# A change to a kernel

A Trainium2 kernel in raw Bass. Each change is traced through the code before it is run; then its result is given, and at the end why.

## The inputs

From the reference program:

~~~python
kernel_name = 'mk_early_fusion_d2_tok_img256_r4_790c99'
~~~

The reference program's inputs, by name, type and shape:

~~~text
x: float32 [64, 64, 64, 4]
txt: float32 [64, 32, 64]
L0_tok_W: float32 [128, 4]
L0_tok_b: float32 [128]
L0_attn_Win: float32 [64, 64]
L0_attn_bin_: float32 [64]
L0_attn_Wout: float32 [64, 64]
L0_attn_bout: float32 [64]
L0_attn_A: float32 [4, 64, 64]
L0_attn_Bm: float32 [4, 64, 64]
L0_attn_Cm: float32 [4, 64, 64]
L0_attn_Dm: float32 [4, 64, 64]
L0_ffn_gate_w: float32 [64, 16]
L0_ffn_gate_b: float32 [16]
L0_ffn_w1: float32 [16, 64, 128]
L0_ffn_b1: float32 [16, 128]
L0_ffn_w2: float32 [16, 128, 64]
L0_ffn_b2: float32 [16, 64]
L0_ffn_gamma: float32 [64]
L0_ffn_beta: float32 [64]
L1_attn_Wq: float32 [64, 512]
L1_attn_bq: float32 [512]
L1_attn_Wk: float32 [64, 512]
L1_attn_bk: float32 [512]
L1_attn_Wv: float32 [64, 512]
L1_attn_bv: float32 [512]
L1_attn_Wu: float32 [512, 64]
L1_attn_bu: float32 [64]
L1_ffn_U_i: float32 [64, 64]
L1_ffn_V_i: float32 [64, 64]
L1_ffn_b_i: float32 [64]
L1_ffn_U_f: float32 [64, 64]
L1_ffn_V_f: float32 [64, 64]
L1_ffn_b_f: float32 [64]
L1_ffn_U_c: float32 [64, 64]
L1_ffn_V_c: float32 [64, 64]
L1_ffn_b_c: float32 [64]
L1_ffn_U_o: float32 [64, 64]
L1_ffn_V_o: float32 [64, 64]
L1_ffn_b_o: float32 [64]
~~~

## The kernel

This version passes the check below. Parts that the changes do not touch are left out, as marked.

~~~python
from contextlib import ExitStack
import concourse.bass as bass
from concourse import mybir
F32 = mybir.dt.float32
F32R = mybir.dt.float32r
BF16 = mybir.dt.bfloat16
ALU = mybir.AluOpType
ACT = mybir.ActivationFunctionType
AX_X = mybir.AxisListType.X
def early_fusion(nc, x, txt, tok_W, tok_b, Win, bin_, Wout, bout, A, Bm, Cm, Dm,
                 gate_w, gate_b, w1, b1, w2, b2, gamma, beta,
                 Wq, bq, Wk, bk, Wv, bv, Wu, bu,
                 U_i, V_i, b_i, U_c, V_c, b_c, U_o, V_o, b_o, out):
    NB, TX, D, NF = x.shape
    TT = txt.shape[1]
    T = TX + TT
    NM = T // 2
    NK = NM // 2
    TOK = T * NB
    L = A.shape[0]
    HD = tok_W.shape[0]
    E, _, F = w1.shape
    NH = Wq.shape[1] // D
    NP = NH // 2
# ... lines 25 to 27 left out
    NC = NM // CH
    KC = 4
    NJ = NK // KC
    QM = 4
    NQ = NM // QM
    GB = 4
# ... lines 34 to 36 left out
    with ExitStack() as ctx:
        def sb(name, shape, dt=F32):
            return ctx.enter_context(nc.sbuf_tensor(name, shape, dt))
# ... lines 40 to 42 left out
        X = sb("X", [128, NM, D])
        UT = sb("UT", [128, NK, 2, D])
        UF = sb("UF", [128, NK, 128])
        Y1 = sb("Y1", [128, NM * D])
        Y2 = sb("Y2", [128, NM * D])
        XC = sb("XC", [128, NM * D])
        BIG = sb("BIG", [128, 32 * D * NF])
        XS = sb("XS", [128, TOK], F32R)
        ident = sb("ident", [128, 128])
        identb = sb("identb", [128, 128], BF16)
# ... lines 53 to 67 left out
        WQKh = sb("WQKh", [128, 2, NH * D], F32R)
        WQKl = sb("WQKl", [128, 2, NH * D], F32R)
        WB = sb("WB", [128, L, WBW + 1])
        scr = sb("scr", [128, 1])
# ... lines 72 to 81 stand in the diff
        w2s = sb("w2s", [F, E, D])
# ... lines 83 to 89 stand in the diff
        XSg = sb("XSg", [128, 2, GB, T], F32R)
        mask = sb("mask", [T, NP, T], BF16)
        valid = sb("valid", [T, 1])
        Wvs = sb("Wvs", [D, NH * D])
# ... lines 94 to 99 left out
        am = sb("am", [T, 4, 4, NH])
# ... lines 101 to 104 left out
        sems = {}
        def S(name):
            if name not in sems:
# ... lines 108 to 116 stand in the diff
        Rb = Y2[:, 0:2048].rearrange("p (a c) -> p a c", a=4)
        Hb = XC[:, 0:2048].rearrange("p (a c) -> p a c", a=4)
        XF = BIG[0:D + 1, 0:TOK]
        CW = 1024
        Xcen, Xsqr, Xnrm = [t[:, 0:512].rearrange("p (m d) -> p m d", d=D) for t in (XC, Y2, Y1)]
        AO = BIG[:, 0:TOK]
        QK = [t.rearrange("p (a c) -> p a c", a=2 * NP) for t in (UT[:, :, :, :].rearrange("p k h d -> p (k h d)"),
                                                                  UF[:, :, :].rearrange("p k c -> p (k c)"))]
        Pb = Y1[0:T, 0:4 * NH * T].rearrange("p (n a h j) -> p n a h j", n=4, a=2, h=NP)
        XT = XC[0:T, NP * GB * T:NP * GB * T + 2 * GB * D].rearrange("p (n b d) -> p n b d", n=2, b=GB)
        PT = Y2[0:T, 0:2 * NH * T].rearrange("p (n a c) -> p n a c", n=2, a=2)
# ... lines 128 to 137 left out
        Ynrm = Y1[:, 1024:1536].rearrange("p (m d) -> p m d", d=D)
# ... lines 139 to 187 left out
        def ln_pool(pool, p, dst, order=range(NC)):
            for i, c in enumerate(order):
# ... lines 190 to 194 left out
                pool.tensor_tensor(dst(c), XC[:, c * 512:c * 512 + 512].rearrange("p (a d) -> p a d", d=D),
                                   st[:, 3, sc].unsqueeze(2).to_broadcast([128, CH, D]), ALU.mult).then_inc(S("ln_o"), 1)
# ... lines 197 to 200 left out
        def ln_part(r):
            return slice(r * CH, (r + 1) * CH)
# ... lines 203 to 208 left out
        def bank4(b):
            return PS[:, b, :].rearrange("p (k c) -> p k c", k=KC)
        def grant(eng, name, n):
            for _ in range(n):
# ... lines 213 to 218 stand in the diff
                if c >= 2:
                    pe.wait_ge(S("xs_l"), 2 * (c - 1))
                for k in range(4):
                    last = pe.transpose(PS[:, 4 + c % 2, k * 128:k * 128 + 128],
                                        X[:, c * CH + 2 * k:c * CH + 2 * k + 2, :].rearrange("p m d -> p (m d)"), ident[:, :])
                last.then_inc(S("xs_tp"), 1)
                if c:
                    after(c - 1)
            after(NC - 1)
        def xs_act(act, after):
# ... lines 229 to 247 stand in the diff
        def att_loop(eng, step):
            for k in range(8):
                step(0, k, first=True)
            with eng.Fori(1, NB // 8 - 1) as i:
                for k in range(8):
                    step(i, k)
            for k in range(8):
                step(NB // 8 - 1, k, last=True)
            for k in range(DRAIN):
                step(NB // 8, k, drain=True)
        block = ctx.enter_context(nc.Block())
        @block.sync
        def _(sp):
            sp.dma_start(wtok[:, 0:NF], tok_W).then_inc(S("ld_tok"), 16)
            sp.dma_start(wtok[:, NF:NF + 1], tok_b.rearrange("(p a) -> p a", a=1)).then_inc(S("ld_tok"), 16)
            xv = x.rearrange("b (m s) i f -> s b m (i f)", s=2)
            for c in XFOLD:
                for s in range(2):
                    sp.dma_start(Xr[64 * s:64 * s + 64, c * CH:(c + 1) * CH, :],
                                 xv[s, :, c * CH:(c + 1) * CH, :]).then_inc(S("ld_x%d" % c), 16)
            tv = txt.rearrange("b (m s) d -> s b m d", s=2)
            for s in range(2):
                sp.dma_start(H[64 * s:64 * s + 64, TX // 2:NM, :], tv[s]).then_inc(S("ld_txt"), 16)
            sp.wait_ge(S("bds0"), 1)
            for s in range(2):
                r = slice(64 * s, 64 * s + 64)
                sp.dma_start(bds[r, 0, r], Win).then_inc(S("ld_bd"), 16)
                sp.dma_start(bds[r, 1:L + 1, r], Dm.rearrange("l o i -> o l i")).then_inc(S("ld_bd"), 16)
                sp.dma_start(bds[r, L + 1, r], Wout).then_inc(S("ld_bd"), 16)
# ... lines 277 to 283 stand in the diff
                sp.dma_start(WQs[64 * s:64 * s + 64, 1, :], Wk).then_inc(S("ld_w1"), 16)
            sp.dma_start(b1s[:, :], b1).then_inc(S("ld_moe"), 16)
            sp.dma_start(w2s[:, :, :], w2.rearrange("e f h -> f e h")).then_inc(S("ld_moe"), 16)
            for g in range(3):
                sp.dma_start(b2f[E * g:E * g + E, 0, :], b2).then_inc(S("ld_moe"), 16)
            for k in range(2):
                sp.dma_start(bqk[:, k, :], (bq, bk)[k].rearrange("(c p) -> p c", p=128), allow_slow_non_contiguous=True).then_inc(S("ld_at"), 16)
            sp.dma_start(bvs[:, :], bv.rearrange("(c p) -> p c", p=128), allow_slow_non_contiguous=True).then_inc(S("ld_at"), 16)
            sp.dma_start(bus[0:D, 0:1], bu.rearrange("(p a) -> p a", a=1)).then_inc(S("ld_at"), 16)
            sp.dma_start(Wvs[:, :], Wv).then_inc(S("ld_at"), 16)
            sp.dma_start(Wus[:, :, :], Wu.rearrange("(c p) o -> p c o", p=128)).then_inc(S("ld_at"), 16)
            for dst, lo, hi in ((UIO, (U_i, b_i), (U_o, b_o)), (UG, (U_c, b_c), None), (VIO, (V_i, None), (V_o, None)),
                                (VG, (V_c, None), None)):
                for h, (w, b) in enumerate((lo, hi) if hi else (lo,)):
                    sp.dma_start(dst[0:D, 64 * h:64 * h + 64], w).then_inc(S("ld_ls"), 16)
                    if b is not None:
                        sp.dma_start(dst[D:D + 1, 64 * h:64 * h + 64], b.rearrange("(a n) -> a n", a=1)).then_inc(S("ld_ls"), 16)
            for t, v, n in ((gbr, gate_b, E), (gam, gamma, D), (bet, beta, D)):
                sp.dma_start(t[:, :], v.rearrange("(a n) -> a n", a=1).to_broadcast([128, n])).then_inc(S("ld_moe"), 16)
            ov = out.rearrange("b (m s) d -> s b m d", s=2)
            with sp.Fori(0, T // 4) as i:
                sp.wait_ge(S("l_out"), 2 * i + 2)
                for h in range(2):
                    sp.dma_start(ov[h, :, bass.ds(2 * i, 2), :], X[64 * h:64 * h + 64, bass.ds(2 * i, 2), :]).then_inc(S("st"), 16)
            sp.wait_ge(S("st"), 16 * 2 * (T // 4))
        @block.gpsimd
        def _(pool):
            done = {}
            def seq(ins, name):
                done[name] = done.get(name, 0) + 1
                ins.then_inc(S(name), 1)
                pool.wait_ge(S(name), done[name])
            seq(pool.memset(bds[:, :, :], 0.0), "bds0")
            seq(pool.memset(ident[:, :], 0.0), "id0")
            seq(pool.affine_select(out=ident[:, :], in_=ident[:, :], compare_op=ALU.not_equal, fill=1.0,
                               base=0, pattern=[[-1, 128]], channel_multiplier=1), "ident")
            seq(pool.memset(o128[:, :], 1.0 / HD), "cst")
            seq(pool.memset(cD[:, :], 1.0 / D), "cst")
            seq(pool.memset(mhalf[:, :], -0.5), "cst")
            seq(pool.memset(WB[:, :, :], 0.0), "cst")
            seq(pool.memset(lnab[:, :, 0], 1.0 / D), "cst")
            seq(pool.memset(lnab[:, :, 1], EPS), "cst")
            seq(pool.memset(lnab[:, L - 1, 0:1], (1.0 + EPS) / D), "cst")
            seq(pool.memset(lnab[:, L - 1, 1:2], EPS * EPS), "cst")
# ... lines 328 to 335 stand in the diff
                               pattern=[[0, NP], [-1, T]], channel_multiplier=1), "mask")
            seq(pool.affine_select(out=valid[:, :], in_=valid[:, :], compare_op=ALU.is_gt, fill=0.0, base=0,
                               pattern=[[0, 1]], channel_multiplier=1), "mask")
# ... lines 339 to 348 stand in the diff
                seq(pool.tensor_scalar(t, t, f, None, ALU.mult), "wsc")
            pool.wait_ge(S("ld_moe"), 16 * 8)
            seq(pool.memset(b2p[:, :, D:2 * D], 0.0), "b2z")
            for i in range(3):
                seq(pool.tensor_copy(b2p[:, i, 0:D], b2f[:, i % 2, :]), "b2c")
                if i < 2:
                    seq(pool.tensor_tensor(b2f[:, (i + 1) % 2, :], b2f[:, i % 2, :], b2p[:, i, 0:D], ALU.subtract), "b2c")
            pool.wait_ge(S("ln_c"), NC)
            pool.wait_ge(S("ld_bd"), 16 * 8)
            pool.tensor_tensor(H[:, :, :], H[:, :, :], boutr[:, :].unsqueeze(1).to_broadcast([128, NM, D]), ALU.add).then_inc(S("hb"), 1)
            with pool.Fori(0, L) as l:
# ... lines 360 to 363 left out
            pool.tensor_tensor(H[:, :, :], H[:, :, :], bet[:, :].unsqueeze(1).to_broadcast([128, NM, D]), ALU.add).then_inc(S("hb"), 1)
# ... lines 365 to 367 left out
            with pool.Fori(0, NC - 1) as j:
                for r, dst in ((0, Ygam), (1, Ynrm)):
                    power(j, r)
                    pool.wait_ge(S("ln_r"), ln_no(j, r))
                    pool.tensor_tensor(dst, Ycen[:, r, :, :], st[:, 3, ln_part(r)].unsqueeze(2).to_broadcast([128, CH, D]),
                                       ALU.mult).then_inc(S("ln_o"), 1)
                    if r == 0:
                        pool.wait_ge(S("ln_o"), ln_no(j, r))
                        pool.tensor_tensor(dst, dst, gam[:, :].unsqueeze(1).to_broadcast([128, CH, D]), ALU.mult).then_inc(S("f_g"), 1)
# ... lines 377 to 379 left out
            def step(i, k, first=False, last=False, drain=False):
# ... lines 381 to 404 left out
        def _(act):
# ... lines 406 to 415 left out
            for i, c in enumerate(XFOLD):
                act.wait_ge(S("ld_x%d" % c), 32)
                act.activation(H[:, c * CH:(c + 1) * CH, :].rearrange("p m d -> p (m d)"), xcol(c, 0), ACT.Identity,
                               bias=wm[:, NF:NF + 1], scale=wm[:, 0:1]).then_inc(S("tok0"), 1)
# ... lines 420 to 427 left out
            with act.Fori(0, L) as l:
                act.activation(scr[:, :], mhalf[:, 0:1], ACT.Gelu)
                for w in range(NJ + 3):
                    if w < NJ:
# ... lines 432 to 435 left out
                        for a in range(2 * KC):
                            last = act.activation(Y2[:, sl][:, a * D:(a + 1) * D], PS[:, w % 3, a * D:(a + 1) * D], ACT.Gelu,
                                                bias=Cc[:, w * KC + a // 2, a % 2:a % 2 + 1])
# ... lines 439 to 444 left out
                    if 0 <= w - 3 < NJ:
                        j = w - 3
                        act.wait_ge(S("s_tp"), l * NJ + NJ + j + 1)
                        act.activation(UF[:, j * KC:(j + 1) * KC, :], bank4(4 + j % 2), ACT.Copy).then_inc(S("s_uf"), 1)
            ln_act(act, 1)
            def gates_exp(p):
                m = slice(*GPART[p])
                act.wait_ge(S("gchain"), gates_done(p, GEXP))
                act.activation(gs[:, 4, m], gs[:, 3, m], ACT.Exp).then_inc(S("g_exp"), 1)
            xs_act(act, lambda c: gates_exp(0) if c == 4 else None)
            act.wait_ge(S("p_wvt"), 1)
# ... lines 456 to 462 stand in the diff
                act.wait_ge(S("ln_c"), ln_no(j, r))
                act.activation(Ysqr[:, r, :, :], Ycen[:, r, :, :], ACT.Square).then_inc(S("ln_q"), 1)
# ... lines 465 to 496 stand in the diff
                hi_part(NC - 1, a)
            def q_evac(g, par, tile, bank):
                sc, bi = (D ** -0.5, bqk[:, 0, tile:tile + 1]) if tile < NP else (1.0, bqk[:, 1, tile - NP:tile - NP + 1])
                act.wait_ge(S("a_q"), 2 * NP * g + tile + 1)
                act.activation(QK[par][:, tile, :], PS[:, bank, 0:GB * T], ACT.Identity, bias=bi, scale=sc).then_inc(S("q_ev"), 1)
            def step(i, k, first=False, last=False, drain=False):
                B, g, bb = 8 * i + k, 2 * i + k // 4, k % 4
                nextq = not drain and not (last and k >= 4)
                if (bb == 0 and not first) or (drain and k == 3):
# ... lines 506 to 508 left out
                    ps = PS[:, 1, 0:GB * T].rearrange("p (b t) -> p b t", b=GB)
                    act.activation(o[:, :, 1:T], ps[:, :, 1:T], ACT.Identity, bias=bus[:, 1:2]).then_inc(S("o_ev"), 1)
                    act.activation(o[:, :, 0:1], ps[:, :, 0:1], ACT.Identity, bias=bus[:, 0:1]).then_inc(S("o_ev"), 1)
                if bb == 1 and not drain:
# ... lines 513 to 515 left out
                    act.activation(XT[:, (k // 4) % 2, :, :], PS[0:T, 1, 0:GB * D].rearrange("p (b d) -> p b d", d=D), ACT.Copy).then_inc(S("xt_ev"), 1)
# ... lines 517 to 575 left out
        def _(dve):
# ... lines 577 to 591 left out
            for i, c in enumerate(XFOLD):
                dve.wait_ge(S("tok0"), i + 1)
                hc = H[:, c * CH:(c + 1) * CH, :].rearrange("p m d -> p (m d)")
                for f in range(1, NF):
                    if f > 1:
                        dve.wait_ge(S("tokf"), (NF - 1) * i + f - 1)
                    dve.scalar_tensor_tensor(hc, xcol(c, f), wm[:, f:f + 1], hc, ALU.mult, ALU.add).then_inc(S("tokf"), 1)
                krylov(i)
            def ready(c):
                if c in XFOLD:
                    dve.wait_ge(S("tokf"), (NF - 1) * (XFOLD.index(c) + 1))
# ... lines 603 to 614 left out
            for j in range(NJ):
                dve.wait_ge(S("w_mm"), j + 1)
                dve.tensor_tensor(ssm_cols(UT, j).rearrange("p (a d) -> p a d", d=D),
                                  PS[:, j % 3, :].rearrange("p (a d) -> p a d", d=D),
# ... lines 619 to 630 stand in the diff
                for s in range(2):
                    dve.tensor_copy(Cc[64 * s:64 * s + 64, :, :], cps[:, :, :, s]).then_inc(S("s_cc"), 1)
                dve.wait_ge(S("s_cc"), 2 * l + 2)
                def back(j):
                    n = l * NJ + j + 1
                    sj = slice(j * KC * 2, (j + 1) * KC * 2)
                    dve.wait_ge(S("s_q"), n)
                    dve.tensor_reduce(st[:, 2, sj], Y2[:, j * 512:j * 512 + 512].rearrange("p (a d) -> p a d", d=D),
                                      AX_X, ALU.add).then_inc(S("s_v0"), 1)
                    dve.wait_ge(S("s_v0"), n)
                    dve.tensor_scalar(st[:, 2, sj], st[:, 2, sj], lnab[:, bass.ds(l, 1), 0], lnab[:, bass.ds(l, 1), 1],
                                      ALU.mult, ALU.add).then_inc(S("s_v"), 1)
                for j in range(NJ):
# ... lines 644 to 648 left out
                    dve.tensor_tensor(y, Y2[:, j * 512:j * 512 + 512], ssm_cols(UT, j), ALU.add).then_inc(S("s_y"), 1)
# ... lines 650 to 652 left out
                    dve.tensor_reduce(st[:, 0, sj], y3, AX_X, ALU.add).then_inc(S("s_s"), 1)
                    dve.wait_ge(S("s_s"), n)
                    dve.scalar_tensor_tensor(XC[:, j * 512:j * 512 + 512].rearrange("p (a d) -> p a d", d=D),
                                             st[:, 0, sj].unsqueeze(2).to_broadcast([128, KC * 2, D]), -1.0 / D, y3,
                                             ALU.mult, ALU.add).then_inc(S("s_c"), 1)
                back(NJ - 1)
            dve.wait_ge(S("hb"), 1)
            for j in range(NJ):
                dve.wait_ge(S("o_mm"), j + 1)
                hv = view_km(H)[:, j * KC:(j + 1) * KC, :, :]
                dve.tensor_tensor(hv, PS[:, j % 3, :].rearrange("p (k h d) -> p k h d", h=2, d=D), hv, ALU.add).then_inc(S("o_h"), 1)
            ln_dve(dve, 1, H, lambda c: dve.wait_ge(S("o_h"), 2 * (c % (NC // 2)) + 2))
            def gate(p, k):
                a, b = GPART[p]
                n = b - a
                def tile(i):
                    return Y1[:, NM * E * i:NM * E * (i + 1)].rearrange("p (m e) -> p m e", e=E)[:, a:b, :]
                def stat(i):
                    return gs[:, i, a:b]
                def spread(i):
# ... lines 673 to 679 stand in the diff
                elif k == GEXP:
                    dve.wait_ge(S("g_exp"), p + 1)
# ... lines 682 to 718 stand in the diff
                op.then_inc(S("gchain"), 1)
            def first_gates(c):
                if c == 1:
# ... lines 722 to 732 stand in the diff
            dve.tensor_tensor(bus[0:D, 1:2], PS[0:D, 6, NP * D:NP * D + 1], bus[0:D, 0:1], ALU.add).then_inc(S("NPt"), 1)
            def settle(j, k):
                def step(*ks):
# ... lines 736 to 742 stand in the diff
                        dve.tensor_tensor(y, ps, y, ALU.add).then_inc(S("mo_y"), 1)
                    else:
                        dve.wait_ge(S("mo_tp"), 2 * j + q + 1)
                        dve.tensor_tensor(y, ps, X[:, bass.ds(j * CH + q * QM, QM), :], ALU.add).then_inc(S("mo_y"), 1)
                if step(8):
                    dve.wait_ge(S("f_g"), j + 1)
                    h = H[:, bass.ds(j * CH, CH), :]
                    dve.tensor_tensor(h, h, Ygam, ALU.add).then_inc(S("f_h"), 1)
                    dve.wait_ge(S("f_h"), j + 1)
                r = 0 if k < 8 else 1
                src = H[:, bass.ds(j * CH, CH), :] if r else Ysum
                if step(4, 9):
                    if not r:
                        dve.wait_ge(S("mo_y"), 4 * j + 4)
                    dve.tensor_reduce(st[:, 0, ln_part(r)], src, AX_X, ALU.add).then_inc(S("ln_s"), 1)
                if step(5, 10):
                    dve.wait_ge(S("ln_s"), ln_no(j, r))
                    dve.scalar_tensor_tensor(Ycen[:, r, :, :], st[:, 0, ln_part(r)].unsqueeze(2).to_broadcast([128, CH, D]), -1.0 / D,
                                             src, ALU.mult, ALU.add).then_inc(S("ln_c"), 1)
                if step(6, 11):
                    dve.wait_ge(S("ln_q"), ln_no(j, r))
                    dve.tensor_reduce(st[:, 2, ln_part(r)], Ysqr[:, r, :, :], AX_X, ALU.add).then_inc(S("ln_v0"), 1)
                if step(7, 12):
                    dve.wait_ge(S("ln_v0"), ln_no(j, r))
                    dve.tensor_scalar(st[:, 2, ln_part(r)], st[:, 2, ln_part(r)], 1.0 / D, EPS, ALU.mult, ALU.add).then_inc(S("ln_v"), 1)
# ... lines 768 to 776 stand in the diff
                        n = i * 2 * E + qq * E + e
                        dve.wait_ge(S("m_r"), n + 5)
                        dve.wait_ge(S("m_g"), n + 1)
                        dve.wait_ge(S("m_d"), n + 1)
# ... lines 781 to 796 stand in the diff
                    dst = (Ygam, Ynrm)[r]
                    dve.wait_ge(S("ln_r"), ln_no(NC - 1, r))
                    dve.tensor_tensor(dst, Ycen[:, r, :, :], st[:, 3, ln_part(r)].unsqueeze(2).to_broadcast([128, CH, D]),
                                      ALU.mult).then_inc(S("ln_o"), 1)
                    if r == 0:
                        dve.wait_ge(S("ln_o"), ln_no(NC - 1, r))
                        dve.tensor_tensor(dst, dst, gam[:, :].unsqueeze(1).to_broadcast([128, CH, D]), ALU.mult).then_inc(S("f_g"), 1)
            xsb = XS[:, :].rearrange("p (t b) -> p b t", b=NB)
            def step(i, k, first=False, last=False, drain=False):
                B, g, bb = 8 * i + k, 2 * i + k // 4, k % 4
                gp = (k // 4) % 2
                if bb == 2 and not drain and not last:
                    dve.wait_ge(S("a_q"), 2 * NP * g + 2 * NP)
                    dve.wait_ge(S("a_xt"), g + 1)
                    dve.tensor_copy(XSg[:, gp, :, :], xsb[:, bass.ds(GB * g + 2 * GB, GB), :]).then_inc(S("a_st"), 1)
                if has(1, k, first, drain):
                    s1 = am[:, (k - 1) % 4, :, :]
                    dve.wait_ge(S("a_e"), B)
                    dve.tensor_reduce(s1[:, 1, :], Pb[:, (k - 1) % 4, :, :, :].rearrange("p a h j -> p (a h) j"),
                                      AX_X, ALU.add).then_inc(S("a_sm"), 1)
                    dve.wait_ge(S("a_sm"), B)
                    dve.reciprocal(s1[:, 2, :], s1[:, 1, :]).then_inc(S("a_rc"), 1)
                    dve.wait_ge(S("a_rc"), B)
                    dve.tensor_scalar(s1[:, 3, :], s1[:, 2, :], valid[:, 0:1], None, ALU.mult).then_inc(S("a_rv"), 1)
                if drain:
                    return
                ps = PS[0:T, 2 + 2 * (k % 2):4 + 2 * (k % 2), 0:NP * T].rearrange("p a (h j) -> p a h j", h=NP)
# ... lines 824 to 837 left out
            def att_residual(c):
                for a in range(2):
                    for q in (2 * c, 2 * c + 1):
                        ps = PS[:, 4 + q % 4, :].rearrange("p (m a d) -> p m a d", a=2, d=D)
# ... lines 842 to 905 left out
        def _(pe):
# ... lines 907 to 1023 left out
            for j in range(NJ):
# ... lines 1025 to 1028 left out
                    pe.wait_ge(S("o_h"), j - 2)
                for k in range(KC):
                    last = pe.matmul(PS[:, j % 3, k * 128:k * 128 + 128], UF[:, j * KC + k, :], bdt[:, L + 1, :], start=True, stop=True)
# ... lines 1032 to 1043 stand in the diff
            for c in range(NP):
                last = pe.transpose(PS[:, 7, c * D:(c + 1) * D], Wvs[:, c * 128:(c + 1) * 128], ident[0:D, 0:D])
            last.then_inc(S("p_wvt"), 1)
            pe.wait_ge(S("WvT"), 1)
            for c in range(NP):
                for a in range(2):
                    r = slice(64 * a, 64 * a + 64)
                    pe.matmul(PS[r, 6, c * D:(c + 1) * D], WvT[r, c, :], Wus[r, c, :], start=True, stop=True)
            for c in range(NP):
                last = pe.matmul(PS[0:D, 6, NP * D:NP * D + 1], Wus[:, c, :], bvs[:, c:c + 1], start=(c == 0), stop=(c == NP - 1))
# ... lines 1054 to 1128 stand in the diff
                for a in range(2):
                    last = pe.matmul(PS[:, bank, 0:GB * T], W[a][:, tile // NP, (tile % NP) * 128:(tile % NP + 1) * 128],
                                     XSg[:, par, :, :].rearrange("p b t -> p (b t)"), start=(a == 0), stop=(a == 1))
                last.then_inc(S("a_q"), 1)
            def step(i, k, first=False, last=False, drain=False):
                B, g, bb = 8 * i + k, 2 * i + k // 4, k % 4
                gp = (k // 4) % 2
# ... lines 1136 to 1301 left out
~~~

## The check

Each version is built for the chip and then run in the instruction-level simulator with its race detector on. The run must end, and the outputs must be finite and agree with the reference within bounds. A version can fail by a data race, a semaphore race, a deadlock, NaN or inf, wrong values, a read of memory that it has not written, or a refusal by the build. The simulator fills memory that was never written with NaN and refuses most reads of bytes that still belong to an earlier tile. The race detector takes semaphore waits and drains, with what follows from them, as order. Queue order serves between TensorE's matmuls and transposes, except in the row-tile case below; on another engine it does not order a compute instruction's write after an earlier compute instruction's read, whatever the distance. It also counts as data races, when nothing orders them, two engines on one PSUM bank and 32-partition quadrant, reads included; two matmuls from different row tiles of one tiling mode into one bank and quadrant; and two Pool instructions in which different Q7 cores both read or both write the same 16 partitions, the cores being counted from each operand's start partition. A wait on an engine's compute instruction covers its earlier compute instructions. Most reads of SBUF or PSUM bytes last written under another tensor's name are refused, padding included.

## Change 1, to the kernel above

~~~diff
--- before.py
+++ after.py
@@ -72,10 +72,8 @@
         lnab = sb("lnab", [128, L, 2])
         Cc = sb("Cc", [128, NK, 2])
         st = sb("st", [128, 4, NM])
-        W1h = sb("W1h", [128, E, F], F32R)
-        W1l = sb("W1l", [128, E, F], F32R)
+        W1f = sb("W1f", [128, E, F])
         GWs = sb("GWs", [128, E])
-        GWhl = sb("GWhl", [128, 2, E], F32R)
         gbr = sb("gbr", [128, E])
         b1s = sb("b1s", [E, F])
         b1T = sb("b1T", [F, E])
@@ -83,7 +81,7 @@
         b2f = sb("b2f", [3 * E, 2, D])
         b2p = sb("b2p", [3 * E, 3, 2 * D], BF16)
         gs = sb("gs", [128, 8, NM])
-        sel = sb("sel", [3 * E, E, F], BF16)
+        sel = sb("sel", [64 + 3 * E, E, F], BF16)
         rev = sb("rev", [128, E])
         gam = sb("gam", [128, D])
         bet = sb("bet", [128, D])
@@ -108,9 +106,10 @@
                 sems[name] = sem(name)
             return sems[name]
         PS = ctx.enter_context(nc.psum_tensor("PS", [128, 8, 512], F32))
-        W1s = Y1[:, 0:E * F].rearrange("p (e f) -> p e f", e=E)
-        WQs = Y1[:, E * F:E * F + 2 * NH * D].rearrange("p (a c) -> p a c", a=2)
-        GPT = UT[:, :, :, :].rearrange("p k h d -> p (k h d)").bitcast(BF16)[:, 0:NM * 3 * E]
+        WQs = Y1[:, 0:2 * NH * D].rearrange("p (a c) -> p a c", a=2)
+        GPX = UT[:, :, :, :].rearrange("p k h d -> p (k h d)").bitcast(BF16)
+        GPT = GPX[:, 0:NM * 3 * E]
+        XD = XS[:, :].bitcast(F32)
         GP = UF[:, :, :].rearrange("p k c -> p (k c)").bitcast(BF16)
         PSb = PS[:, :, :].bitcast(BF16)
         MO = BIG[:, 0:2 * 512]
@@ -213,6 +212,8 @@
                 eng.nop().then_inc(S(name), 1)
         def XSp():
             return XS[:, :].rearrange("p (m a c) -> p m a c", a=2, c=128)
+        def XDp():
+            return XD.rearrange("p (m a c) -> p m a c", a=2, c=128)
         def xs_pe(pe, lnp, after):
             for c in range(NC):
                 pe.wait_ge(S("ln_o"), lnp * NC + c + 1)
@@ -229,19 +230,20 @@
             for c in range(NC):
                 act.wait_ge(S("xs_tp"), c + 1)
                 for a in range(2):
-                    act.activation(XSp()[0:64, 4 * c:4 * c + 4, a, :], bank4(4 + c % 2)[64 * a:64 * a + 64], ACT.Copy).then_inc(S("xs_h"), 1)
+                    act.activation(XDp()[0:64, 4 * c:4 * c + 4, a, :], bank4(4 + c % 2)[64 * a:64 * a + 64], ACT.Copy).then_inc(S("xs_h"), 1)
                 after(c)
         def xs_dve(dve, after):
             for c in range(NC):
                 for a in range(2):
                     dve.wait_ge(S("xs_h"), 2 * c + a + 1)
-                    dve.tensor_tensor(XSp()[64:128, 4 * c:4 * c + 4, a, :], bank4(4 + c % 2)[64 * a:64 * a + 64],
-                                      XSp()[0:64, 4 * c:4 * c + 4, a, :].bitcast(F32), ALU.subtract).then_inc(S("xs_l"), 1)
+                    dve.tensor_copy(XDp()[64:128, 4 * c:4 * c + 4, a, :], bank4(4 + c % 2)[64 * a:64 * a + 64]).then_inc(S("xs_l"), 1)
                 after(c)
         GPART = ((0, 2 * CH), (2 * CH, NM))
-        GOPS, GEXP = 25, 14
+        GOPS, GEXP = 24, 13
         def gates_done(p, k):
             return GOPS * p + k
+        def gate_bank(c):
+            return 2 + c if c < 2 else 7
         def has(d, k, first, drain):
             return not (first and k < d) and not (drain and k >= d)
         DRAIN = 4
@@ -277,7 +279,7 @@
             sp.dma_start(binr[:, :], bin_.rearrange("(a n) -> a n", a=1).to_broadcast([128, D])).then_inc(S("ld_bd"), 16)
             sp.dma_start(boutr[:, :], bout.rearrange("(a n) -> a n", a=1).to_broadcast([128, D])).then_inc(S("ld_bd"), 16)
             for s in range(2):
-                sp.dma_start(W1s[64 * s:64 * s + 64, :, :],
+                sp.dma_start(W1f[64 * s:64 * s + 64, :, :],
                              w1.rearrange("e h f -> h e f")).then_inc(S("ld_w1"), 16)
                 sp.dma_start(GWs[64 * s:64 * s + 64, :], gate_w).then_inc(S("ld_w1"), 16)
                 sp.dma_start(WQs[64 * s:64 * s + 64, 0, :], Wq).then_inc(S("ld_w1"), 16)
@@ -328,8 +330,9 @@
             seq(pool.tensor_copy(identb[:, :], ident[:, :]), "identb")
             seq(pool.memset(sel[:, :, :], 0.0), "sel")
             for g in range(3):
-                seq(pool.affine_select(out=sel[:, :, :], in_=sel[:, :, :], compare_op=ALU.not_equal, fill=1.0,
-                                   base=-E * g, pattern=[[-1, E], [0, F]], channel_multiplier=1), "sel")
+                for r in range(2):
+                    seq(pool.affine_select(out=sel[:, :, :], in_=sel[:, :, :], compare_op=ALU.not_equal, fill=1.0,
+                                       base=-E * g - 64 * r, pattern=[[-1, E], [0, F]], channel_multiplier=1), "sel")
             seq(pool.memset(mask[:, :, :], 0.0), "mask")
             seq(pool.memset(valid[:, :], 1.0), "mask")
             seq(pool.affine_select(out=mask[:, :, :], in_=mask[:, :, :], compare_op=ALU.is_gt, fill=NEG, base=0,
@@ -339,10 +342,8 @@
             for e in range(E):
                 seq(pool.memset(rev[:, e:e + 1], float(E - e)), "rev")
             ln_pool(pool, 0, lambda c: halves(X)[:, c % (NC // 2) * CH:(c % (NC // 2) + 1) * CH, c // (NC // 2), :], order=FOLD)
-            for i, (w, h, lo) in enumerate(((W1s, W1h, W1l), (WQs, WQKh, WQKl), (GWs, GWhl[:, 0, :], GWhl[:, 1, :]))):
-                pool.wait_ge(S("whi"), i + 1)
-                seq(pool.tensor_tensor(lo[:, :, :] if i < 2 else lo, w[:, :, :] if i < 2 else w[:, :],
-                                   (h[:, :, :] if i < 2 else h).bitcast(F32), ALU.subtract), "wlo")
+            pool.wait_ge(S("whi"), 1)
+            seq(pool.tensor_tensor(WQKl[:, :, :], WQs[:, :, :], WQKh[:, :, :].bitcast(F32), ALU.subtract), "wlo")
             pool.wait_ge(S("ld_at"), 16 * 6)
             pool.wait_ge(S("ld_ls"), 16 * 9)
             for t, f in ((bqk[:, 0, :], D ** -0.5), (UIO[:, :], 0.5), (VIO[:, :], 0.25), (VG[:, :], 0.5)):
@@ -456,7 +457,7 @@
             act.activation(WvT[:, :, :], PS[:, 7, 0:NP * D].rearrange("p (c d) -> p c d", d=D), ACT.Copy).then_inc(S("WvT"), 1)
             def gates_out(c):
                 act.wait_ge(S("gp_tp"), c + 1)
-                act.activation(GP[0:3 * E, c * CW:(c + 1) * CW], PSb[0:3 * E, 2 + c % 2, :], ACT.Copy).then_inc(S("gp"), 1)
+                act.activation(GP[0:64 + 3 * E, c * CW:(c + 1) * CW], PSb[0:64 + 3 * E, gate_bank(c), :], ACT.Copy).then_inc(S("gp"), 1)
             for c in range(2):
                 gates_out(c)
             def square(j, r):
@@ -465,32 +466,33 @@
             def hi_part(j, a):
                 if a == 0:
                     act.wait_ge(S("xs_tp"), NC + j + 1)
-                act.activation(XSp()[0:64, bass.ds(4 * j, 4), a, :], bank4(2)[64 * a:64 * a + 64], ACT.Copy).then_inc(S("xs_h"), 1)
+                act.activation(XSp()[0:64, bass.ds(4 * j, 4), a, :], bank4(7)[64 * a:64 * a + 64], ACT.Copy).then_inc(S("xs_h"), 1)
             def experts(i, first=False):
                 for qq in range(2):
                     for e in range(E):
                         n = i * 2 * E + qq * E + e
+                        P = qq * (E // 2) + e // 2
                         act.wait_ge(S("m_z"), n + 1)
                         act.wait_ge(S("m_h"), n + 1)
-                        act.activation(Rb[:, e % 4, :], PS[:, e % 2, :], ACT.Relu, bias=b1T[:, e:e + 1]).then_inc(S("m_r"), 1)
-                        if e == 2 and not (first and qq == 0):
+                        act.activation(Rb[:, e % 4, :], PS[:, e % 4, :], ACT.Relu, bias=b1T[:, e:e + 1]).then_inc(S("m_r"), 1)
+                        if e == 1 and not (first and qq == 0):
                             act.wait_ge(S("m_d"), i * 2 * E + qq * E + 4)
-                            act.activation(MO[:, (1 - qq) * 512:(2 - qq) * 512], PS[:, 7 - qq, :], ACT.Copy).then_inc(S("m_mo"), 1)
+                            act.activation(MO[:, (1 - qq) * 512:(2 - qq) * 512], PS[:, 6, :], ACT.Copy).then_inc(S("m_mo"), 1)
                         if first and (qq, e) == (0, 12):
                             gates_exp(1)
-                        if first and (qq, e) in ((1, 13), (1, 14)):
-                            for c in range(NC - 4 + 2 * (e - 13), NC - 2 + 2 * (e - 13)):
-                                gates_out(c)
-                        if not first:
-                            if (qq, e) in ((0, 11), (1, 4)):
-                                square(i - 1, qq)
-                            if (qq, e) in ((1, 11), (1, 12)):
-                                hi_part(i - 1, e - 11)
+                        if first and P >= 12 and e % 2:
+                            gates_out(P - 10)
+                        if not first and e % 2:
+                            if P in (7, 12):
+                                square(i - 1, (P - 7) // 5)
+                            if P == 14:
+                                hi_part(i - 1, 0)
+                                hi_part(i - 1, 1)
             experts(0, first=True)
             with act.Fori(1, NC) as i:
                 experts(i)
             act.wait_ge(S("m_d"), NQ * E + 4)
-            act.activation(MO[:, 512:1024], PS[:, 7, :], ACT.Copy).then_inc(S("m_mo"), 1)
+            act.activation(MO[:, 512:1024], PS[:, 6, :], ACT.Copy).then_inc(S("m_mo"), 1)
             for r in range(2):
                 square(NC - 1, r)
             for a in range(2):
@@ -619,12 +621,10 @@
                                   binr[:, :].unsqueeze(1).to_broadcast([128, KC * 2, D]), ALU.add).then_inc(S("w_u"), 1)
                 if j == 1:
                     dve.wait_ge(S("ld_w1"), 16 * 8)
-                    dve.tensor_copy(W1h[:, :, :], W1s[:, :, :]).then_inc(S("whi"), 1)
                     dve.tensor_copy(WQKh[:, :, :], WQs[:, :, :]).then_inc(S("whi"), 1)
-                    dve.tensor_copy(GWhl[:, 0, :], GWs[:, :]).then_inc(S("whi"), 1)
             dve.wait_ge(S("p_b1"), 1)
             dve.tensor_copy(b1T[:, :], PS[:, 7, 0:E]).then_inc(S("b1T"), 1)
-            dve.wait_ge(S("wlo"), 3)
+            dve.wait_ge(S("wlo"), 1)
             with dve.Fori(0, L) as l:
                 dve.wait_ge(S("s_cps"), l + 1)
                 cps = PS[0:64, 6, 0:T].rearrange("p (h k s) -> p k h s", h=2, s=2)
@@ -673,7 +673,7 @@
                     return stat(i).unsqueeze(2).to_broadcast([128, n, E])
                 LG, SC, K1, K2 = tile(0), tile(1), tile(2), tile(3)
                 revb = rev[:, :].unsqueeze(1).to_broadcast([128, n, E])
-                lps = PS[:, 0:NM // 16, :].rearrange("p b (m a e) -> p (b m) a e", a=2, e=E)[:, a:b, :, :]
+                lps = PS[:, 0:2, 0:NM // 2 * E].rearrange("p r (q e) -> p q r e", e=E)[:, a // 2:b // 2, :, :]
                 gp = GPT.rearrange("p (m g e) -> p m g e", g=3, e=E)[:, a:b, :, :]
                 if k == 0:
                     dve.wait_ge(S("gt_mm"), b // CH)
@@ -682,37 +682,36 @@
                 if p or k:
                     dve.wait_ge(S("gchain"), gates_done(p, k))
                 if k == 0:
-                    op = dve.tensor_tensor(LG, lps[:, :, 1, :], gbr[:, :].unsqueeze(1).to_broadcast([128, n, E]), ALU.add)
-                elif k == 1:
-                    op = dve.tensor_tensor(LG, lps[:, :, 0, :], LG, ALU.add)
+                    op = dve.tensor_tensor(LG.rearrange("p (q r) e -> p q r e", r=2), lps,
+                                           gbr[:, :].unsqueeze(1).unsqueeze(1).to_broadcast([128, n // 2, 2, E]), ALU.add)
+                elif k in (1, 7):
+                    op = dve.tensor_reduce(stat(k // 7), LG, AX_X, ALU.max)
                 elif k in (2, 8):
-                    op = dve.tensor_reduce(stat(k // 8), LG, AX_X, ALU.max)
+                    op = dve.tensor_tensor(SC, LG, spread(k // 8), ALU.is_equal)
                 elif k in (3, 9):
-                    op = dve.tensor_tensor(SC, LG, spread(k // 8), ALU.is_equal)
+                    op = dve.tensor_tensor(SC, SC, revb, ALU.mult)
                 elif k in (4, 10):
-                    op = dve.tensor_tensor(SC, SC, revb, ALU.mult)
+                    op = dve.tensor_reduce(stat(2), SC, AX_X, ALU.max)
                 elif k in (5, 11):
-                    op = dve.tensor_reduce(stat(2), SC, AX_X, ALU.max)
-                elif k in (6, 12):
-                    op = dve.tensor_tensor(K1 if k == 6 else K2, revb, spread(2), ALU.is_equal)
-                elif k == 7:
+                    op = dve.tensor_tensor(K1 if k == 5 else K2, revb, spread(2), ALU.is_equal)
+                elif k == 6:
                     op = dve.scalar_tensor_tensor(LG, K1, -3e38, LG, ALU.mult, ALU.add)
+                elif k == 12:
+                    op = dve.tensor_tensor(stat(3), stat(1), stat(0), ALU.subtract)
                 elif k == 13:
-                    op = dve.tensor_tensor(stat(3), stat(1), stat(0), ALU.subtract)
+                    op = dve.tensor_scalar(stat(5), stat(4), 1.0, None, ALU.add)
                 elif k == 14:
-                    op = dve.tensor_scalar(stat(5), stat(4), 1.0, None, ALU.add)
+                    op = dve.reciprocal(stat(6), stat(5))
                 elif k == 15:
-                    op = dve.reciprocal(stat(6), stat(5))
-                elif k == 16:
                     op = dve.tensor_tensor(stat(7), stat(4), stat(6), ALU.mult)
-                elif k in (17, 18):
-                    K = K1 if k == 17 else K2
-                    op = dve.tensor_tensor(K, K, spread(k - 11), ALU.mult)
-                elif k == 19:
+                elif k in (16, 17):
+                    K = K1 if k == 16 else K2
+                    op = dve.tensor_tensor(K, K, spread(k - 10), ALU.mult)
+                elif k == 18:
                     op = dve.tensor_tensor(LG, K1, K2, ALU.add)
-                elif k in (20, 22, 24):
-                    op = dve.tensor_copy(gp[:, :, (k - 20) // 2, :], (LG, SC, K1)[(k - 20) // 2])
-                elif k == 21:
+                elif k in (19, 21, 23):
+                    op = dve.tensor_copy(gp[:, :, (k - 19) // 2, :], (LG, SC, K1)[(k - 19) // 2])
+                elif k == 20:
                     op = dve.tensor_tensor(SC, LG, gp[:, :, 0, :], ALU.subtract)
                 else:
                     op = dve.tensor_tensor(K1, SC, gp[:, :, 1, :], ALU.subtract)
@@ -722,11 +721,10 @@
                     dve.wait_ge(S("ld_moe"), 16 * 8)
                     dve.wait_ge(S("rev"), E)
                 if c >= 2:
-                    for k in range((0, 7, 14, 20)[c - 2], (7, 14, 20, GOPS)[c - 2]):
+                    for k in range((0, 6, 13, 19)[c - 2], (6, 13, 19, GOPS)[c - 2]):
                         gate(0, k)
             xs_dve(dve, first_gates)
-            for k in range(2):
-                gate(1, k)
+            gate(1, 0)
             dve.wait_ge(S("p_np"), 1)
             dve.memset(bus[D:128, :], 0.0).then_inc(S("bus0"), 1)
             dve.tensor_copy(NPt[:, :, :], PS[:, 6, 0:NP * D].rearrange("p (c d) -> p c d", d=D)).then_inc(S("NPt"), 1)
@@ -736,7 +734,7 @@
                     return k in ks
                 if step(0, 1, 2, 3):
                     q, odd = k // 2, k % 2
-                    ps = PS[:, 2 + q, :].rearrange("p (m a d) -> p m a d", a=2, d=D)[:, :, odd, :]
+                    ps = PS[:, 7, :].rearrange("p (m a d) -> p m a d", a=2, d=D)[:, :, odd, :]
                     y = Ysum[:, q * QM:(q + 1) * QM, :]
                     if odd:
                         dve.wait_ge(S("mo_y"), 4 * j + k)
@@ -768,9 +766,9 @@
                 if step(13, 14):
                     a = k - 13
                     dve.wait_ge(S("xs_h"), 2 * (NC + j) + a + 1)
-                    dve.tensor_tensor(XSp()[64:128, bass.ds(4 * j, 4), a, :], bank4(2)[64 * a:64 * a + 64],
+                    dve.tensor_tensor(XSp()[64:128, bass.ds(4 * j, 4), a, :], bank4(7)[64 * a:64 * a + 64],
                                       XSp()[0:64, bass.ds(4 * j, 4), a, :].bitcast(F32), ALU.subtract).then_inc(S("xs_l"), 1)
-            SETTLE = [(0, e) for e in (5, 6, 7, 8, 9, 10, 12, 13)] + [(1, e) for e in (1, 2, 3, 5, 6, 12, 13)]
+            SETTLE = {2: (0, 1), 4: (2, 3), 5: (4,), 6: (5,), 7: (6, 7), 9: (8,), 10: (9,), 11: (10,), 12: (11, 12), 15: (13, 14)}
             def experts(i, first=False):
                 for qq in range(2):
                     for e in range(E):
@@ -781,16 +779,17 @@
                         dve.tensor_tensor(Hb[:, e % 4, :], PS[:, 4 + e % 2, :], Rb[:, e % 4, :], ALU.mult).then_inc(S("m_h"), 1)
                         step = qq * E + e
                         if first and step < 12:
-                            gate(1, step + 2)
-                        if first and GEXP <= step < GOPS:
-                            gate(1, step)
-                        if not first and (qq, e) in SETTLE:
-                            settle(i - 1, SETTLE.index((qq, e)))
+                            gate(1, step + 1)
+                        if first and 14 <= step <= GOPS:
+                            gate(1, step - 1)
+                        if not first and e % 2:
+                            for k in SETTLE.get(step // 2, ()):
+                                settle(i - 1, k)
             experts(0, first=True)
             dve.wait_ge(S("hb"), 2)
             with dve.Fori(1, NC) as i:
                 experts(i)
-            for k in range(len(SETTLE)):
+            for k in range(15):
                 settle(NC - 1, k)
                 if k in (7, 12):
                     r = 0 if k == 7 else 1
@@ -1032,12 +1031,13 @@
                 last.then_inc(S("o_mm"), 1)
             def logits(c):
                 if c == 0:
-                    pe.wait_ge(S("wlo"), 3)
+                    pe.wait_ge(S("ld_w1"), 16 * 8)
                     pe.wait_ge(S("o_h"), NJ)
                 pe.wait_ge(S("xs_l"), 2 * c + 2)
                 for m in range(c * CH, (c + 1) * CH):
-                    last = pe.matmul(PS[:, m // 16, (m % 16) * 2 * E:(m % 16 + 1) * 2 * E], XS[:, m * 128:(m + 1) * 128],
-                                     GWhl[:, :, :].rearrange("p a e -> p (a e)"), start=True, stop=True)
+                    r = slice(64 * (m % 2), 64 * (m % 2) + 64)
+                    last = pe.matmul(PS[:, m % 2, m // 2 * E:(m // 2 + 1) * E], XD[r, m * 128:(m + 1) * 128],
+                                     GWs[r, :], start=True, stop=True)
                 last.then_inc(S("gt_mm"), 1)
             xs_pe(pe, 1, logits)
             pe.wait_ge(S("ld_at"), 16 * 6)
@@ -1054,75 +1054,83 @@
             last.then_inc(S("p_np"), 1)
             def gates_turn(c):
                 if c >= 2:
-                    pe.wait_ge(S("gp"), c - 1)
+                    pe.wait_ge(S("gp"), c)
                 for k in range(8):
-                    last = pe.transpose(PSb[0:3 * E, 2 + c % 2, k * 128:(k + 1) * 128],
-                                        GPT[:, (c * 8 + k) * 3 * E:(c * 8 + k + 1) * 3 * E], identb[:, :])
+                    o = (c * 8 + k) * 3 * E
+                    last = pe.transpose(PSb[:, gate_bank(c), k * 128:(k + 1) * 128],
+                                        GPX[:, o:o + 64].unsqueeze(1).to_broadcast([128, 2, 64]), identb[:, :])
                 last.then_inc(S("gp_tp"), 1)
-            pe.wait_ge(S("gchain"), gates_done(1, 2))
+            pe.wait_ge(S("gchain"), gates_done(1, 1))
             pe.wait_ge(S("identb"), 1)
             for c in range(2):
                 gates_turn(c)
             pe.wait_ge(S("NPt"), 2)
             pe.wait_ge(S("b2c"), 5)
             pe.wait_ge(S("b2z"), 1)
-            pe.wait_ge(S("sel"), 4)
+            pe.wait_ge(S("sel"), 7)
             pe.wait_ge(S("ld_moe"), 16 * 8)
             grant(pe, "m_r", 4)
             grant(pe, "m_h", 4)
             grant(pe, "m_d", 4)
             grant(pe, "m_mo", 2)
-            def sums_out(j):
-                pe.wait_ge(S("m_mo"), 2 * j + 4)
-                pe.wait_ge(S("xs_l"), 2 * (NC + j))
-                for q in range(2):
-                    for k in range(QM):
-                        last = pe.transpose(PS[:, 2 + q, k * 128:(k + 1) * 128], MO[:, q * 512 + k * 128:q * 512 + (k + 1) * 128], ident[:, :])
-                    last.then_inc(S("mo_tp"), 1)
+            def sums_out(j, q):
+                pe.wait_ge(S("m_mo"), 2 * j + q + 3)
+                if q:
+                    pe.wait_ge(S("mo_y"), 4 * j + 2)
+                else:
+                    pe.wait_ge(S("xs_l"), 2 * (NC + j))
+                for k in range(QM):
+                    last = pe.transpose(PS[:, 7, k * 128:(k + 1) * 128], MO[:, q * 512 + k * 128:q * 512 + (k + 1) * 128], ident[:, :])
+                last.then_inc(S("mo_tp"), 1)
             def norm_out(j):
                 pe.wait_ge(S("ln_o"), ln_no(j, 1))
+                pe.wait_ge(S("mo_y"), 4 * j + 4)
                 for k in range(4):
-                    last = pe.transpose(PS[:, 2, k * 128:k * 128 + 128], Ynrm[:, 2 * k:2 * k + 2, :].rearrange("p m d -> p (m d)"), ident[:, :])
+                    last = pe.transpose(PS[:, 7, k * 128:k * 128 + 128], Ynrm[:, 2 * k:2 * k + 2, :].rearrange("p m d -> p (m d)"), ident[:, :])
                 last.then_inc(S("xs_tp"), 1)
-            def experts(i, first=False):
-                for qq in range(2):
-                    col = i * 1024 + qq * 512
-                    def down(q, e):
-                        pe.wait_ge(S("m_h"), i * 2 * E + q * E + e + 5)
-                        pe.matmul(PS[64 * (e % 2):64 * (e % 2) + 64, 6 + q % 2, :], w2s[:, e, :], Hb[:, e % 4, :],
-                                  start=False, stop=(e >= E - 2)).then_inc(S("m_d"), 1)
-                    for e in range(E):
-                        n = i * 2 * E + qq * E + e
-                        if e == 0:
-                            pe.wait_ge(S("gp"), i + 1)
-                            pe.wait_ge(S("m_mo"), i * 2 + qq + 1)
-                        pe.wait_ge(S("m_h"), n + 3)
-                        pe.wait_ge(S("m_r"), n + 1)
-                        pe.matmul(PS[:, e % 2, :], W1h[:, e, :], XS[:, bass.ds(col, 512)], start=True, stop=False)
-                        pe.matmul(PS[:, e % 2, :], W1l[:, e, :], XS[:, bass.ds(col, 512)], start=False, stop=True).then_inc(S("m_z"), 1)
-                        if e == 0:
-                            for g in range(3):
-                                pe.matmul(PS[:, 6 + qq, :], b2p[:, g, :], GP[0:3 * E, bass.ds(col, 512)], start=(g == 0), stop=False)
-                        pe.matmul(PS[:, 4 + e % 2, :], sel[:, e, :], GP[0:3 * E, bass.ds(col, 512)], start=True, stop=True).then_inc(S("m_g"), 1)
-                        if e % 2 and not (first and qq == 0 and e == 1):
-                            down(qq if e > 1 else qq - 1, (e - 3) % E)
-                            down(qq if e > 1 else qq - 1, (e - 2) % E)
-                        if first and (qq, e) in ((1, 12), (1, 14)):
-                            pe.wait_ge(S("gchain"), gates_done(1, GOPS))
-                            for c in range(NC - 4 + (e - 12), NC - 2 + (e - 12)):
-                                gates_turn(c)
-                        if not first and (qq, e) == (0, 4):
-                            sums_out(i - 1)
-                        if not first and (qq, e) == (1, 10):
-                            norm_out(i - 1)
-            experts(0, first=True)
-            with pe.Fori(1, NC) as i:
-                experts(i)
-            for e in (E - 2, E - 1):
-                pe.wait_ge(S("m_h"), NQ * E - E + e + 5)
-                pe.matmul(PS[64 * (e % 2):64 * (e % 2) + 64, 6 + (NQ - 1) % 2, :], w2s[:, e, :], Hb[:, e % 4, :],
-                          start=False, stop=True).then_inc(S("m_d"), 1)
-            sums_out(NC - 1)
+            def down(n):
+                q, p = n // E, n % E
+                if p == 0:
+                    pe.wait_ge(S("m_mo"), q + 2)
+                    for g in range(3):
+                        pe.matmul(PS[:, 6, :], b2p[:, g, :], GP[0:3 * E, q * 512:(q + 1) * 512], start=(g == 0), stop=False)
+                for e in (p, p + 1):
+                    pe.matmul(PS[64 * (e % 2):64 * (e % 2) + 64, 6, :], w2s[:, e, :], Hb[:, e % 4, :],
+                              start=False, stop=(p == E - 2)).then_inc(S("m_d"), 1)
+            def up(n):
+                q, p = n // E, n % E
+                pe.wait_ge(S("m_r"), n + 2)
+                for e in (p, p + 1):
+                    r = slice(64 * (e % 2), 64 * (e % 2) + 64)
+                    pe.matmul(PS[:, e % 4, :], W1f[r, e, :], XD[r, q * 512:(q + 1) * 512], start=True, stop=True).then_inc(S("m_z"), 1)
+            def weigh(n):
+                q, p = n // E, n % E
+                pe.wait_ge(S("m_h"), n + 4)
+                for e in (p, p + 1):
+                    r = slice(64 * (e % 2), 64 * (e % 2) + 3 * E)
+                    pe.matmul(PS[:, 4 + e % 2, :], sel[r, e, :], GP[r, q * 512:(q + 1) * 512], start=True, stop=True).then_inc(S("m_g"), 1)
+            for n in range(0, NQ * E, 2):
+                i, P = n // (2 * E), n // 2 % E
+                if n == 0:
+                    pe.wait_ge(S("gp"), 2)
+                if P == 0 and i:
+                    pe.wait_ge(S("gp"), i + 1)
+                up(n)
+                weigh(n)
+                if n:
+                    down(n - 2)
+                if i == 0 and P >= 12:
+                    if P == 12:
+                        pe.wait_ge(S("gchain"), gates_done(1, GOPS))
+                    gates_turn(P - 10)
+                if i and P in (2, 4):
+                    sums_out(i - 1, P // 4)
+                if i and P == 14:
+                    norm_out(i - 1)
+            pe.wait_ge(S("m_h"), NQ * E + 4)
+            down(NQ * E - 2)
+            for q in range(2):
+                sums_out(NC - 1, q)
             norm_out(NC - 1)
             def q_tile(par, tile, bank):
                 W = (WQKh, WQKl)
~~~

### Trace

1. The hunks in order:
- Buffers: W1h, W1l and GWhl go. W1f [128,E,F] fp32 arrives, and sel grows to 64+3E partitions.
- Views: W1s goes, WQs moves to Y1 column 0, and GPX (UT as bf16) and XD (XS as fp32) arrive.
- xs_act and xs_dve: ACT and DVE now put two plain fp32 copies in XS rows 0-63 and 64-127. GOPS becomes 24, GEXP 13, and gate_bank is 2, 3, then 7.
- sync: w1 loads into W1f. Pool: six sel selects and one "wlo" subtract.
- ACT: gates_out copies 112 partitions, hi_part reads bank 7, relu reads banks e%4, MO is read from bank 6.
- DVE: one "whi" copy. The gate chain loses one op, lps reads banks 0 and 1, settle uses bank 7, and SETTLE becomes a dict.
- PE: logits go to bank m%2 by row half. Gate transposes take 64 columns twice. The expert loop is unrolled in pairs as up, weigh, down. sums_out and norm_out use bank 7.

2. Sizes. The old code turned chunks 0-1 and then NC-4..NC-1; the new one turns 0-1 and then P-10 = 2..5, so NC = 6. Four transposes cover two m each per chunk, so CH = 8 and NM = 48. The two 64-partition halves give NB = 64. The step numbering (e up to 14, pairs below E) gives E = 16, 3E = 48 and NQ = 12. GPART is (0,16) and (16,48).

3. Weights. W1f and GWs are loaded on both halves, with eight DMAs on ld_w1, and logits(0) waits `16 * 8`. "whi" reaches 1 and Pool waits 1. "wlo" reaches 1 and DVE waits 1. The sel count is 1 memset + 6 selects = 7, and PE waits 7. Base -16g-64r puts ones at partition 16g+64r+e, which is right for both halves. These close.

4. Row tiles. Logits: even m uses rows 0-63 into bank 0, odd m uses rows 64-127 into bank 1. up: even e uses rows 0-63 into banks 0 and 2, odd e uses rows 64-127 into banks 1 and 3. weigh: bank 4 takes rows from 0, bank 5 rows from 64. No bank receives two row tiles of one mode from these. Closed by the `m % 2`, `e % 4` and `4 + e % 2` indices.

5. XS contents. ACT writes XD rows 0-63 and increments xs_h. DVE waits xs_h 2c+a+1, copies rows 64-127 and increments xs_l. `pe.wait_ge(S("xs_l"), 2 * c + 2)` covers both copies, because DVE had waited for ACT's. Closed.

6. The logits banks. The old code wrote `PS[:, m // 16, ...]`: part 0 (m 0-15) filled bank 0 only, while m 16-47 filled banks 1 and 2. DVE could therefore read part 0 while PE filled later banks. The new code writes `PS[:, m % 2, m // 2 * E:(m // 2 + 1) * E]`, so both parts lie in banks 0 and 1: part 0 in columns 0-127, part 1 in columns 128-383. Does anything keep PE off those banks while DVE reads part 0?

7. DVE order in xs_dve. For c = 2 the two tensor_copy instructions raise xs_l to 6, then `after(c)` calls first_gates(2), which runs gate(0, k) for k 0..5. gate(0,0) waits `S("gt_mm"), b // CH` = 2 and runs `dve.tensor_tensor(LG..., lps, ...)` over PS banks 0 and 1, columns 0-127, all 128 partitions.

8. PE order in xs_pe. At c = 2 it waits xs_l 2, transposes into bank 4 and runs logits(1), which brings gt_mm to 2. At c = 3 it waits ln_o and xs_l 4, transposes into bank 5 and runs logits(2). That waits xs_l 6 and then issues m = 16..23 into banks 0 and 1, columns 128-191.

9. Ordering between the two. logits(2) needs xs_l 6, raised by DVE before gate(0,0) is issued. gate(0,0) needs gt_mm 2, raised before logits(2). Both are released at about the same moment. The gate signals gchain, and PE's first gchain wait is `gates_done(1, 1)`, after all of xs_pe. No xs_pe wait up to logits(2) covers it: the first that comes after gate(0,0) on DVE is that of logits(3), with xs_l 8. In the other direction, gate(0,0) would need gt_mm 3, and its wait is 2. So a TensorE write and a VectorE read share one bank and all four quadrants unordered. The Trainium skill's PSUM page says that disjoint columns of one bank still collide, and the check counts this as a race.

10. Part 1 for contrast: gate(1,0) waits gt_mm 6, after all logits, so its read of banks 0 and 1 is ordered. The first up() waits m_r, granted on PE after the gchain wait 25, which covers gate(1,0). The fault is confined to part 0.

11. Gate transposes. For m = 15, `GPX[:, o:o + 64]` spans 720..783, and 768..783 belong to m = 16. Does gate(1,19) race that read? It runs at DVE step 20 after `m_g` 21, a PE matmul issued after gates_turn(1), so it is ordered. Those bytes are still UT's fp32 data seen as bf16, and so are 2304..2319 for m = 47. Low halves of fp32 words can look like NaN or inf. They land in GP rows 48-63, while the matmuls read rows 0-47 and 64-111, so no product takes them. This is possible junk on the way, later in time than step 9.

12. Bank 7. gates_turn(2) waits gp 2. WvT's evacuation of bank 7 is before gates_out(0) on ACT, so that wait covers it. gates_turn(3) waits gp 3, so bank 7 is free each time. sums_out(j,0) waits xs_l 2(NC+j), sums_out(j,1) waits mo_y 4j+2, and norm_out waits mo_y 4j+4. Each covers the previous reader. At j = 0, xs_l 12 is already met; gates_out(5) is the last earlier reader, and gp 6 is needed. Chunk 1's P = 2 follows up() waits on m_r, which ACT raises after gates_out(5). Closed.

13. Bank 6. down at p = 0 waits m_mo q+2: two grants, then one count per quarter copied, so q = 1 waits 3, after quarter 0's copy. ACT makes that copy at e = 1 after m_d 4+16q. PE has issued down of the last pair by then, after weigh of pair 0, which needs m_h n+4 from the previous quarter. No cycle appears.

14. Weighing: the only certain fault is steps 6 to 9, where parity banking put both gate parts into the same two banks while the part-0 wait stayed at gt_mm 2. It occurs in the gating phase, before the expert loop and before the junk columns of step 11 are read. The forecast is a data race by PSUM bank conflict between logits(2) on TensorE and gate(0,0) on VectorE.

Verdict before the run: it fails with a data race (chance of passing: 4 in 100).

### Result

The version was refused by the build.

~~~text
AssertionError: matmul: the stationary operand (lhsT) lowers to [[6144, 128], [0, 2], [1, 64]], which must be a [K, M] pattern with exactly one free dimension (got 3 dims including the partition dim); slice or rearrange lhsT so its free dims merge (the compiler back end: "RHS AP can only have one free dimension")
  line 1307, in kernel: early_fusion(nc, *args, out)
  line 904, in early_fusion: @block.tensor
  line 1066, in _: gates_turn(c)
  line 1060, in gates_turn: last = pe.transpose(PSb[:, gate_bank(c), k * 128:(k + 1) * 128],
~~~

## Trying a fix

The refused operand is the transpose's data input, its stationary operand. [6144, 128] is UT's bf16 row over 128 partitions; [0, 2] and [1, 64] are the two free dims that `GPX[:, o:o + 64].unsqueeze(1).to_broadcast([128, 2, 64])` makes. A stride-0 repeat cannot merge with a unit-stride run, and the stationary side allows one free dim. The change's broadcast set this off. Two transposes of the same 48 columns, into partitions 0-47 and 64-111, supply both copies; a materialised duplicate would need more buffer and writes. `gates_out` must then skip rows 48-63, so it copies each half and signals after the second. No other printed stationary operand repeats. The separate bank race of step 9 stands behind this refusal; giving part 1 banks 2 and 3 cures it.

~~~diff
--- before.py
+++ after.py
@@ -458,5 +458,7 @@
             def gates_out(c):
                 act.wait_ge(S("gp_tp"), c + 1)
-                act.activation(GP[0:64 + 3 * E, c * CW:(c + 1) * CW], PSb[0:64 + 3 * E, gate_bank(c), :], ACT.Copy).then_inc(S("gp"), 1)
+                for r in (0, 64):
+                    last = act.activation(GP[r:r + 3 * E, c * CW:(c + 1) * CW], PSb[r:r + 3 * E, gate_bank(c), :], ACT.Copy)
+                last.then_inc(S("gp"), 1)
             for c in range(2):
                 gates_out(c)
@@ -674,5 +676,5 @@
                 LG, SC, K1, K2 = tile(0), tile(1), tile(2), tile(3)
                 revb = rev[:, :].unsqueeze(1).to_broadcast([128, n, E])
-                lps = PS[:, 0:2, 0:NM // 2 * E].rearrange("p r (q e) -> p q r e", e=E)[:, a // 2:b // 2, :, :]
+                lps = PS[:, 2 * p:2 * p + 2, 0:NM // 2 * E].rearrange("p r (q e) -> p q r e", e=E)[:, a // 2:b // 2, :, :]
                 gp = GPT.rearrange("p (m g e) -> p m g e", g=3, e=E)[:, a:b, :, :]
                 if k == 0:
@@ -1037,5 +1039,5 @@
                 for m in range(c * CH, (c + 1) * CH):
                     r = slice(64 * (m % 2), 64 * (m % 2) + 64)
-                    last = pe.matmul(PS[:, m % 2, m // 2 * E:(m // 2 + 1) * E], XD[r, m * 128:(m + 1) * 128],
+                    last = pe.matmul(PS[:, 2 * (c >= 2) + m % 2, m // 2 * E:(m // 2 + 1) * E], XD[r, m * 128:(m + 1) * 128],
                                      GWs[r, :], start=True, stop=True)
                 last.then_inc(S("gt_mm"), 1)
@@ -1058,6 +1060,7 @@
                 for k in range(8):
                     o = (c * 8 + k) * 3 * E
-                    last = pe.transpose(PSb[:, gate_bank(c), k * 128:(k + 1) * 128],
-                                        GPX[:, o:o + 64].unsqueeze(1).to_broadcast([128, 2, 64]), identb[:, :])
+                    for r in (0, 64):
+                        last = pe.transpose(PSb[r:r + 3 * E, gate_bank(c), k * 128:(k + 1) * 128],
+                                            GPT[:, o:o + 3 * E], identb[:, :])
                 last.then_inc(S("gp_tp"), 1)
             pe.wait_ge(S("gchain"), gates_done(1, 1))
~~~

Each transpose now has a stationary operand of one free dim, and the junk columns disappear. One gp count still follows both copies. Part 0's logits stay in banks 0 and 1 while part 1 fills banks 2 and 3, which the gate transposes reuse only after gate(1,0). The risks are a column tile starting at partition 64 for a 48-row transpose, an earlier use of bank 3 in left-out lines, and faults in the unrolled expert loop that the refusal hid. A pass is somewhat likelier than not. Chance of passing: 62 in 100.

The patched version passed the check.

The pass confirms that the builder accepts two 48-row transposes, one of them starting at partition 64; the patched version was not run on a chip. The patch cures the refused operand, and by the printed waits the race of step 9, which no run tested alone. It gives up the single transpose and single ACT copy per block. For step 9, by the printed waits, `gate(0, 0)` waiting for gt_mm 3 would also serve, since `logits(3)` waits for xs_l 8, which DVE raises after that read; it would give up the overlap with `logits(2)`. A wait for gt_mm 6 in that place would deadlock, because the later logits need xs_l counts that DVE raises only after `gate(0, 0)`.

## Why change 1 failed

The deciding rule comes from the message: a stationary operand is a `[K, M]` pattern with exactly one free dimension. The Trainium skill's TensorE page gives `out = in.T @ identity` for a transpose, which puts the data in the place of `lhsT`. Before the change the data was a plain slice of `GPT`, `3 * E` columns at unit step, so it met the rule.

The trace in hindsight. Step 11 missed this. It quoted only `GPX[:, o:o + 64]`, checked which columns it covers, and left off `.unsqueeze(1).to_broadcast([128, 2, 64])`, although step 1 had noted "64 columns twice". That this pattern is legal as a stationary operand was assumed. The other transposes printed in the kernel pass a slice or a `rearrange("p m d -> p (m d)")` that merges.

Step 14's "only certain fault" is therefore false. The race of steps 6 to 9 was not run, since no program was built. By the printed waits it stands in the failing version, and the patched version does not have it: `logits` and `lps` both place part 1 in banks 2 and 3. The junk columns of step 11 are gone there too, because each transpose takes only `3 * E` columns.

To carry over. When a change broadcasts, slices or reshapes the data operand of a TensorE transpose or the lhsT of a matmul, write out its step and count pairs and check that the free dimensions merge into one, before tracing any ordering.
